# Preamble rescheduled: weight splitting, scaling and tail work redistributed over the scalar, vector, GpSimd and tensor engines

A Trainium2 kernel in raw Bass, reviewed for correctness before it was run.

## The reference

~~~python
import numpy as np
import jax
import jax.numpy as jnp
def _softmax(x, axis=-1):
    return jax.nn.softmax(x, axis=axis)
def _gelu(x):
    return jax.nn.gelu(x, approximate=True)
def _silu(x):
    return jax.nn.silu(x)
def _sigmoid(x):
    return jax.nn.sigmoid(x)
def _layernorm(x, axis=-1, eps=1e-05):
    m = jnp.mean(x, axis=axis, keepdims=True)
    v = jnp.var(x, axis=axis, keepdims=True)
    return (x - m) / jnp.sqrt(v + eps)
def _scatter_add(tgt, idx, src, axis=0):
    return tgt.at[idx].add(src)
def _segment_sum(src, seg, n):
    return jax.ops.segment_sum(src, seg, n)
kernel_name = 'mk_lm_tower_d1_tok_ids2048_r4_351864'
def setup_inputs(seed: int=0):
    np.random.seed(seed)
    _w = jnp.asarray
    def _rec_inputs():
        import jax
        import jax.numpy as jnp
        _rk = jax.random.key(seed)
        x = jax.random.randint(jax.random.fold_in(_rk, 1), (1, 2048), 0, 128, jnp.int32)
        return x
    x = _rec_inputs()
    def _L0_tok_setup():
        import jax, jax.numpy as jnp
        import numpy as np
        VOCAB = 128
        D_VIS = 512
        D_TXT = 512
        EPS = 1e-06
        VOCAB_OFFSET = 0
        def rms_norm(x, weight, eps):
            xf = x.astype(jnp.float32)
            var = jnp.mean(xf * xf, axis=-1, keepdims=True)
            normed = xf * jax.lax.rsqrt(var + eps)
            if weight is not None:
                normed = normed * weight.astype(jnp.float32)
            return normed.astype(x.dtype)
        key = jax.random.key(seed)
        k_ids, k_emb, k_w, k_proj = jax.random.split(key, 4)
        input_ids = jax.random.randint(k_ids, (8, 1024), 0, VOCAB, dtype=jnp.int64)
        emb_table = jax.random.normal(k_emb, (VOCAB, D_VIS), dtype=jnp.float32) * 0.02
        norm_weight = jnp.ones((D_VIS,), dtype=jnp.float32) + 0.01 * jax.random.normal(k_w, (D_VIS,), dtype=jnp.float32)
        proj_weight = jax.random.normal(k_proj, (D_TXT, D_VIS), dtype=jnp.float32) * 0.02
        return {'input_ids': input_ids, 'emb_table': emb_table, 'norm_weight': norm_weight, 'proj_weight': proj_weight}
    _L0_tok_all = _L0_tok_setup()
    _L0_tok_in = {k: v for k, v in _L0_tok_all.items() if k in ('emb_table', 'norm_weight', 'proj_weight')}
    del _L0_tok_all
    def _L0_attn_setup():
        import jax, jax.numpy as jnp
        import numpy as np
        D_MODEL = 512
        N_HEADS = 16
        HEAD_DIM = D_MODEL // N_HEADS
        B, T = (2, 512)
        key = jax.random.key(seed)
        ks = jax.random.split(key, 9)
        s = 0.02
        x = jax.random.normal(ks[0], (B, T, D_MODEL), dtype=jnp.float32)
        Wq = jax.random.normal(ks[1], (N_HEADS, D_MODEL, HEAD_DIM), dtype=jnp.float32) * s
        bq = jax.random.normal(ks[2], (N_HEADS, HEAD_DIM), dtype=jnp.float32) * s
        Wk = jax.random.normal(ks[3], (N_HEADS, D_MODEL, HEAD_DIM), dtype=jnp.float32) * s
        bk = jax.random.normal(ks[4], (N_HEADS, HEAD_DIM), dtype=jnp.float32) * s
        Wv = jax.random.normal(ks[5], (N_HEADS, D_MODEL, HEAD_DIM), dtype=jnp.float32) * s
        bv = jax.random.normal(ks[6], (N_HEADS, HEAD_DIM), dtype=jnp.float32) * s
        Wo = jax.random.normal(ks[7], (D_MODEL, D_MODEL), dtype=jnp.float32) * s
        bo = jax.random.normal(ks[8], (D_MODEL,), dtype=jnp.float32) * s
        return {'x': x, 'Wq': Wq, 'bq': bq, 'Wk': Wk, 'bk': bk, 'Wv': Wv, 'bv': bv, 'Wo': Wo, 'bo': bo}
    _L0_attn_all = _L0_attn_setup()
    _L0_attn_in = {k: v for k, v in _L0_attn_all.items() if k in ('Wq', 'bq', 'Wk', 'bk', 'Wv', 'bv', 'Wo', 'bo')}
    del _L0_attn_all
    def _L0_ffn_setup():
        import jax, jax.numpy as jnp
        import numpy as np
        HID = 512
        INTER = 2048
        NEXP = 8
        TOPK = 2
        EPS = 1e-05
        def _mock_fused_moe(x, selected_experts, routing_weights, expert_weight):
            y = jnp.einsum('bsh,hd->bsd', x, expert_weight)
            scale = routing_weights.sum(axis=-1, keepdims=True)
            return y * scale
        key = jax.random.key(seed)
        ks = jax.random.split(key, 6)
        s = lambda fan_in: 1.0 / np.sqrt(fan_in)
        return {'hidden_states': jax.random.normal(ks[0], (4, 1024, HID), dtype=jnp.float32), 'gate_w': jax.random.uniform(ks[1], (HID, NEXP), jnp.float32, -s(HID), s(HID)), 'up_w': jax.random.uniform(ks[2], (HID, INTER), jnp.float32, -s(HID), s(HID)), 'down_w': jax.random.uniform(ks[3], (INTER, HID), jnp.float32, -s(INTER), s(INTER)), 'expert_weight': jax.random.normal(ks[4], (HID, HID), dtype=jnp.float32), 'ln_gamma': jnp.ones((HID,), jnp.float32), 'ln_beta': jnp.zeros((HID,), jnp.float32)}
    _L0_ffn_all = _L0_ffn_setup()
    _L0_ffn_in = {k: v for k, v in _L0_ffn_all.items() if k in ('gate_w', 'up_w', 'down_w', 'expert_weight', 'ln_gamma', 'ln_beta')}
    del _L0_ffn_all
    return {'x': x, 'L0_tok_emb_table': _L0_tok_in['emb_table'], 'L0_tok_norm_weight': _L0_tok_in['norm_weight'], 'L0_tok_proj_weight': _L0_tok_in['proj_weight'], 'L0_attn_Wq': _L0_attn_in['Wq'], 'L0_attn_bq': _L0_attn_in['bq'], 'L0_attn_Wk': _L0_attn_in['Wk'], 'L0_attn_bk': _L0_attn_in['bk'], 'L0_attn_Wv': _L0_attn_in['Wv'], 'L0_attn_bv': _L0_attn_in['bv'], 'L0_attn_Wo': _L0_attn_in['Wo'], 'L0_attn_bo': _L0_attn_in['bo'], 'L0_ffn_gate_w': _L0_ffn_in['gate_w'], 'L0_ffn_up_w': _L0_ffn_in['up_w'], 'L0_ffn_down_w': _L0_ffn_in['down_w'], 'L0_ffn_expert_weight': _L0_ffn_in['expert_weight'], 'L0_ffn_ln_gamma': _L0_ffn_in['ln_gamma'], 'L0_ffn_ln_beta': _L0_ffn_in['ln_beta']}
def reference(x, L0_tok_emb_table, L0_tok_norm_weight, L0_tok_proj_weight, L0_attn_Wq, L0_attn_bq, L0_attn_Wk, L0_attn_bk, L0_attn_Wv, L0_attn_bv, L0_attn_Wo, L0_attn_bo, L0_ffn_gate_w, L0_ffn_up_w, L0_ffn_down_w, L0_ffn_expert_weight, L0_ffn_ln_gamma, L0_ffn_ln_beta):
    import jax
    import jax.numpy as jnp
    def _L0_tok_ref(input_ids, emb_table, norm_weight, proj_weight):
        import jax, jax.numpy as jnp
        import numpy as np
        VOCAB = 128
        D_VIS = 512
        D_TXT = 512
        EPS = 1e-06
        VOCAB_OFFSET = 0
        def rms_norm(x, weight, eps):
            xf = x.astype(jnp.float32)
            var = jnp.mean(xf * xf, axis=-1, keepdims=True)
            normed = xf * jax.lax.rsqrt(var + eps)
            if weight is not None:
                normed = normed * weight.astype(jnp.float32)
            return normed.astype(x.dtype)
        hard_emb = emb_table[input_ids - VOCAB_OFFSET]
        hard_emb_norm = rms_norm(hard_emb, norm_weight, EPS)
        proj = jnp.einsum('bsd,ed->bse', hard_emb_norm, proj_weight)
        return rms_norm(proj, None, EPS)
    def _L0_attn_ref(x, Wq, bq, Wk, bk, Wv, bv, Wo, bo):
        import jax, jax.numpy as jnp
        import numpy as np
        D_MODEL = 512
        N_HEADS = 16
        HEAD_DIM = D_MODEL // N_HEADS
        B, T = (2, 512)
        Bn, Tn, C = x.shape
        H, _, D = Wq.shape
        scale = D ** (-0.5)
        q = jnp.einsum('btc,hcd->bhtd', x, Wq) + bq[None, :, None, :]
        k = jnp.einsum('btc,hcd->bhtd', x, Wk) + bk[None, :, None, :]
        v = jnp.einsum('btc,hcd->bhtd', x, Wv) + bv[None, :, None, :]
        scores = jnp.einsum('bhtd,bhsd->bhts', q, k) * scale
        neg = jnp.finfo(scores.dtype).min
        causal = jnp.triu(jnp.full((Tn, Tn), neg, dtype=scores.dtype), k=1)
        probs = jax.nn.softmax(scores + causal, axis=-1)
        y = jnp.einsum('bhts,bhsd->bhtd', probs, v)
        y = y.transpose(0, 2, 1, 3).reshape(Bn, Tn, H * D)
        return y @ Wo + bo
    def _L0_ffn_ref(hidden_states, gate_w, up_w, down_w, expert_weight, ln_gamma, ln_beta):
        import jax, jax.numpy as jnp
        import numpy as np
        HID = 512
        INTER = 2048
        NEXP = 8
        TOPK = 2
        EPS = 1e-05
        def _mock_fused_moe(x, selected_experts, routing_weights, expert_weight):
            y = jnp.einsum('bsh,hd->bsd', x, expert_weight)
            scale = routing_weights.sum(axis=-1, keepdims=True)
            return y * scale
        residuals = hidden_states
        logits = jnp.einsum('bsh,he->bse', hidden_states, gate_w)
        routing_weights, selected_experts = jax.lax.top_k(logits, TOPK)
        h = jnp.einsum('bsh,hi->bsi', residuals, up_w)
        h = jnp.square(jax.nn.relu(h))
        shared_out = jnp.einsum('bsi,ih->bsh', h, down_w)
        moe_out = _mock_fused_moe(hidden_states, selected_experts, routing_weights, expert_weight)
        y = shared_out + moe_out
        mu = y.mean(axis=-1, keepdims=True)
        var = jnp.mean(jnp.square(y - mu), axis=-1, keepdims=True)
        return (y - mu) * jax.lax.rsqrt(var + EPS) * ln_gamma + ln_beta
    h = _L0_tok_ref(x, L0_tok_emb_table, L0_tok_norm_weight, L0_tok_proj_weight)
    h = h + _L0_attn_ref(_layernorm(h, axis=-1), L0_attn_Wq, L0_attn_bq, L0_attn_Wk, L0_attn_bk, L0_attn_Wv, L0_attn_bv, L0_attn_Wo, L0_attn_bo)
    h = h + _L0_ffn_ref(_layernorm(h, axis=-1), L0_ffn_gate_w, L0_ffn_up_w, L0_ffn_down_w, L0_ffn_expert_weight, L0_ffn_ln_gamma, L0_ffn_ln_beta)
    return h
_drawn_inputs = setup_inputs
def setup_inputs(seed=0):
    import zlib
    import numpy as np
    out = dict(_drawn_inputs(seed))
    spreads = {'L0_ffn_ln_gamma': (1.0, 0.2), 'L0_ffn_ln_beta': (0.0, 0.1)}
    factors = {'L0_tok_norm_weight': 24.455,
     'L0_attn_Wq': 8.0,
     'L0_attn_bq': 8.0,
     'L0_attn_Wk': 8.0,
     'L0_attn_bk': 64.0,
     'L0_attn_bv': 5.484,
     'L0_attn_bo': 2.849,
     'L0_ffn_up_w': 4.428,
     'L0_ffn_down_w': 3.903}
    for name, (base, spread) in spreads.items():
        noise = np.random.default_rng([zlib.crc32(name.encode()), seed]).standard_normal(out[name].shape)
        drawn = base * np.exp(spread * noise) if base else spread * noise
        out[name] = jnp.asarray(drawn.astype(out[name].dtype))
    for name, factor in factors.items():
        out[name] = (out[name] * factor).astype(out[name].dtype)
    return out
~~~

## The kernel before

This version passed the check below.

Parts that the change does not touch are left out, as marked.

~~~python
import concourse.bass as bass
from concourse import mybir
from contextlib import ExitStack
F32 = mybir.dt.float32
F16 = mybir.dt.float16
I32 = mybir.dt.int32
ALU = mybir.AluOpType
ACT = mybir.ActivationFunctionType
AX = mybir.AxisListType
ABSMAX = bass.bass_isa.ReduceOp.absmax
P = 128
SEQ = 2048
DM = 512
KC = DM // P
HEADS = 16
HD = DM // HEADS
INTER = 2048
IC = INTER // P
NEXP = 8
GT = 512
GROUPS = SEQ // GT
TILES = GT // P
HQ = HEADS // 4
UNITS = HQ * TILES
UBUF = 4
RING = 3
EXPERT_BANK = (0, 1, 0, 0)
TOP = 14
XSHIFT = 11
RSHIFT = 17
UP_SCALED, DN_SCALED = 1, 2
VAL_UNIT = 3
UP_BY_DVE = 2
EXPERT_UNIT = 13
DN_HIGH = (9, 10, 12, 13)
DN_SQUARES = (2, 5, 6, 7)
TINY = 1e-18
UNSEEN = 1e28
EPS_RMS = 1e-6
EPS_LN = 1e-5
def tower(nc, ids_col, emb, norm_w, proj_t, wq, wk, wv, bq, bk, bv, wo, bo, up, down, expert, gate, gamma, beta, out):
    ctx = ExitStack()
    with ctx:
        def sb(name, shape, dt):
            return ctx.enter_context(nc.sbuf_tensor(name, shape, dt))
        def sem(name):
            return ctx.enter_context(nc.semaphore(name))
        wo_hl = sb("wo_hl", [P, 2, KC, DM], F16)
        up_hl = sb("up_hl", [P, 2, KC, INTER], F16)
        ex_hl = sb("ex_hl", [P, 2, KC, DM], F16)
        dn_hl = sb("dn_hl", [P, 2, IC, DM], F16)
        gt_hl = sb("gt_hl", [P, 2, KC, NEXP], F16)
        sc_hl = sb("sc_hl", [P, 2, HEADS, P], F16)
        tk_hl = sb("tk_hl", [P, 2, DM], F16)
        oht = sb("oht", [P, SEQ], F16)
        lnc = sb("lnc", [P, SEQ // P, P], F32)
# ... lines 57 to 59 left out
        yt_hl = sb("yt_hl", [P, 2, HQ, GT], F16)
        rawu = sb("rawu", [P, KC * INTER], F32)
        tokr = rawu[:, 0:1024].rearrange("p (b n) -> p b n", b=2)
        xrow = rawu[:, 1024:2048].rearrange("p (b n) -> p b n", b=2)
        h1 = rawu[:, 2048:4096].rearrange("p (j n) -> p j n", j=TILES)
        h1b = rawu[:, 4096:6144].rearrange("p (j n) -> p j n", j=TILES)
        xt_hl = rawu[:, 6144:8192].bitcast(F16).rearrange("p (a k t) -> p a k t", a=2, k=KC)
        rawd = sb("rawd", [P, IC * DM], F32)
        relu = rawd[:, 0:1024].rearrange("p (b n) -> p b n", b=2)
        sqr = rawd[:, 1024:2048].rearrange("p (b n) -> p b n", b=2)
        y = rawd[:, 2048:4096].rearrange("p (j n) -> p j n", j=TILES)
        fin = rawd[:, 4096:5120].rearrange("p (b n) -> p b n", b=2)
# ... lines 72 to 126 left out
        mvx = sb("mvx", [P, TILES, 2], F32)
        vex = sb("vex", [P, TILES], F32)
        rsx = sb("rsx", [P, TILES], F32)
        bny = sb("bny", [P, TILES, 6], F32)
        mvy = sb("mvy", [P, TILES, 2], F32)
# ... lines 132 to 136 left out
        SC, TK, VL, WO, EX, GA, UP, DN = range(8)
        KO, KE, KY = range(3)
        bank = [ctx.enter_context(nc.psum_tensor(f"bank{i}", [P, 512], F32)) for i in range(8)]
        psY, psU, psS, psT = bank[0:4], bank[4:6], bank[6], bank[7]
        count_bank = bank[0:3] + [psS]
        ld = {n: sem("ld_" + n) for n in ("idc", "emb", "nw", "proj", "wq", "wk", "wv", "bqk", "bv", "bo",
                                          "wo", "up0", "up1", "up2", "up3", "gate", "ex", "dn", "gam")}
        s_iota, s_pool0, s_dve, s_act = sem("s_iota"), sem("s_pool0"), sem("s_dve"), sem("s_act")
        s_ohr, s_cnt, s_lnraw, s_unseen, s_lnc = (sem(n) for n in ("s_ohr", "s_cnt", "s_lnraw", "s_unseen", "s_lnc"))
        s_var0, s_rs0, s_row, s_rowT, s_colT, s_proj, s_psb = (sem(n) for n in (
            "s_var0", "s_rs0", "s_row", "s_rowT", "s_colT", "s_proj", "s_psb"))
        s_qkv, s_qk, s_tab, s_ohT, s_oht = sem("s_qkv"), sem("s_qk"), sem("s_tab"), sem("s_ohT"), sem("s_oht")
        s_tsum, s_upsc, s_dnsc, s_vsum, s_ssq, s_ams, s_ssw, s_amw = (sem(n) for n in ("s_tsum", "s_upsc", "s_dnsc", "s_vsum", "s_ssq", "s_ams", "s_ssw", "s_amw"))
        s_mx, s_am, s_scl = sem("s_mx"), sem("s_am"), sem("s_scl")
        s_hi, s_lo, s_val = sem("s_hi"), sem("s_lo"), sem("s_val")
        s_whi, s_wlo, s_uphi, s_uplo, s_dnhi, s_dnlo = (sem(n) for n in (
            "s_whi", "s_wlo", "s_uphi", "s_uplo", "s_dnhi", "s_dnlo"))
        s_scored, s_added, s_max, s_exp, s_rec, s_norm, s_trn, s_pt = (sem(n) for n in (
            "s_scored", "s_added", "s_max", "s_exp", "s_rec", "s_norm", "s_trn", "s_pt"))
        s_pv, s_yh, s_yl = sem("s_pv"), sem("s_yh"), sem("s_yl")
        s_tg, s_wo, s_tokr, s_h1, s_bn, s_agg, s_ve, s_rs, s_x, s_xt, s_xh, s_xl, s_h1b = (sem(n) for n in (
            "s_tg", "s_wo", "s_tokr", "s_h1", "s_bn", "s_agg", "s_ve", "s_rs", "s_x", "s_xt", "s_xh", "s_xl", "s_h1b"))
        s_gate, s_top, s_rout, s_up, s_relu, s_sq, s_sh, s_sl, s_dn, s_ex, s_moe = (sem(n) for n in (
            "s_gate", "s_top", "s_rout", "s_up", "s_relu", "s_sq", "s_sh", "s_sl", "s_dn", "s_ex", "s_moe"))
        s_dt, s_yev, s_bny, s_aggy, s_vey, s_rsy, s_nb, s_zn, s_zg, s_fin = (sem(n) for n in (
            "s_dt", "s_yev", "s_bny", "s_aggy", "s_vey", "s_rsy", "s_nb", "s_zn", "s_zg", "s_fin"))
        s_out = [sem("s_out0"), sem("s_out1")]
        def need(eng, s, value):
            if isinstance(value, int) and value <= 0:
# ... lines 166 to 171 left out
        def _(sp):
# ... lines 173 to 180 left out
            for k in range(2):
                load(rawu[:, k * INTER:(k + 1) * INTER], up[k * P:(k + 1) * P, :], f"up{k}")
            load(wq_sb, wq.rearrange("(k p) n -> p k n", p=P), "wq")
            load(bo_sb, bo.partition_broadcast(P), "bo")
# ... lines 185 to 207 left out
        def _(pool):
# ... lines 209 to 215 left out
            nc.gpsimd.memset(lnb[:, 1:2], -10 * UNSEEN).then_inc(s_pool0, 1)
            pool.wait_ge(s_pool0, 7)
            for m in (ident[:, :], identh):
                nc.gpsimd.affine_select(out=m, in_=m, compare_op=ALU.not_equal, fill=1.0, base=0,
                                        pattern=[[-1, P]], channel_multiplier=1).then_inc(s_pool0, 1)
            nc.gpsimd.affine_select(out=tri[:, :], in_=ones[:, :], compare_op=ALU.is_ge, fill=0.0, base=0,
                                    pattern=[[1, P]], channel_multiplier=-1).then_inc(s_pool0, 1)
            def rsqrt(dst, src, n):
                return nc.gpsimd.tensor_tensor(dst, src, half[:, 0:n], ALU.pow)
            def all_largest(dst, src, n):
                pool.wait_ge(s_mx, n)
                nc.gpsimd.partition_all_reduce(dst, src, P, ABSMAX).then_inc(s_am, 1)
            def token_norm(i):
                pool.wait_ge(s_var0, i + 1)
                rsqrt(stat[:, 1, i:i + 1], stat[:, 0, i:i + 1], 1).then_inc(s_rs0, 1)
            token_norm(0)
            pool.wait_ge(s_ohr, 1)
            tiles = [ohr[:, 4 * b:4 * b + 4, :].rearrange("p j v -> p (j v)") for b in range(3)]
            nc.gpsimd.tensor_tensor(ohr_sum[:, 0], tiles[0], tiles[1], ALU.add).then_inc(s_tsum, 1)
            pool.wait_ge(s_tsum, 1)
            nc.gpsimd.tensor_tensor(ohr_sum[:, 1], ohr_sum[:, 0], tiles[2], ALU.add).then_inc(s_tsum, 1)
            token_norm(1)
            token_norm(2)
            all_largest(am[:, UP:UP + 1], mx[:, UP:UP + 1], 1)
            all_largest(am[:, SC:TK + 1], mx[:, SC:TK + 1], 2)
            def up_low(k):
                raw = rawu[:, k * INTER:(k + 1) * INTER]
                pool.wait_ge(s_uphi, k + 1)
                if k >= UP_SCALED:
                    nc.gpsimd.tensor_tensor(raw, raw, scl[:, UP:UP + 1].broadcast_to([P, INTER]), ALU.mult).then_inc(s_upsc, 1)
                    pool.wait_ge(s_upsc, k - UP_SCALED + 1)
                nc.gpsimd.tensor_tensor(up_hl[:, 1, k], raw, up_hl[:, 0, k], ALU.subtract).then_inc(s_uplo, 1)
            up_low(0)
            up_low(1)
            pool.wait_ge(s_mx, 3)
            nc.gpsimd.partition_all_reduce(am[:, VL:VL + 1], mx[:, VL:VL + 1], P, ABSMAX).then_inc(s_amw, 1)
            nc.gpsimd.partition_all_reduce(am[:, GA:GA + 1], mx[:, GA:GA + 1], P, ABSMAX).then_inc(s_amw, 1)
            pool.wait_ge(s_ssw, 2)
            nc.gpsimd.partition_all_reduce(amw[:, :], ssw[:, :], P, ABSMAX).then_inc(s_amw, 1)
            pool.wait_ge(s_amw, 3)
            nc.gpsimd.tensor_tensor(am[:, WO:EX + 1], amw[:, :], root[:, 0:2], ALU.pow).then_inc(s_am, 1)
            for k in range(2, KC):
                up_low(k)
            def row_norm(j, g):
                pool.wait_ge(s_ve, g * TILES + j + 1)
                rsqrt(rsx[:, j:j + 1], vex[:, j:j + 1], 1).then_inc(s_rs, 1)
            row_norm(0, 0)
            pool.wait_ge(s_ssq, 4)
            nc.gpsimd.partition_all_reduce(ams[:, :], ssq[:, :], P, ABSMAX).then_inc(s_ams, 1)
            pool.wait_ge(s_ams, 1)
            nc.gpsimd.tensor_tensor(ams[:, 0:2], ams[:, 0:2], ams[:, 2:4], ALU.add).then_inc(s_ams, 1)
            pool.wait_ge(s_ams, 2)
            nc.gpsimd.tensor_tensor(ams[:, 0:1], ams[:, 0:1], ams[:, 1:2], ALU.add).then_inc(s_ams, 1)
            pool.wait_ge(s_ams, 3)
            nc.gpsimd.tensor_tensor(am[:, DN:DN + 1], ams[:, 0:1], root[:, 0:1], ALU.pow).then_inc(s_am, 1)
            def down_low(k):
                raw = rawd[:, k * 2048:(k + 1) * 2048]
                pool.wait_ge(s_dnhi, k + 1)
                if k >= DN_SCALED:
                    nc.gpsimd.tensor_tensor(raw, raw, scl[:, DN:DN + 1].broadcast_to([P, INTER]), ALU.mult).then_inc(s_dnsc, 1)
                    pool.wait_ge(s_dnsc, k - DN_SCALED + 1)
                nc.gpsimd.tensor_tensor(dn_hl[:, 1, 4 * k:4 * k + 4], raw.rearrange("p (k n) -> p k n", k=4),
                                        dn_hl[:, 0, 4 * k:4 * k + 4], ALU.subtract).then_inc(s_dnlo, 1)
            down_low(0)
            row_norm(1, 0)
            down_low(1)
            row_norm(2, 0)
            down_low(2)
            down_low(3)
            row_norm(3, 0)
            def row_norms(g):
                for j in range(TILES):
                    row_norm(j, g)
            def row_plus_beta(j, g):
                nc.gpsimd.tensor_tensor(h1b[:, j], h1[:, j], bet, ALU.add).then_inc(s_h1b, 1)
            def finish(j, g):
                pool.wait_ge(s_zn, g * TILES + j + 1)
                nc.gpsimd.tensor_tensor(y[:, j], y[:, j], gam, ALU.mult).then_inc(s_zg, 1)
                pool.wait_ge(s_zg, g * TILES + j + 1)
                pool.wait_ge(s_out[j % 2], g * (8 * TILES) + (j // 2 + 1) * 16)
                nc.gpsimd.tensor_tensor(fin[:, j % 2], y[:, j], h1b[:, j], ALU.add).then_inc(s_fin, 1)
            pool.wait_ge(ld["gam"], 32)
            pool.wait_ge(s_h1, TILES)
            for j in range(TILES):
                row_plus_beta(j, 0)
            with pool.Fori(0, GROUPS - 1) as g:
                row_norms(g + 1)
                pool.wait_ge(s_vey, g + 1)
                rsqrt(rsy[:, :], vey[:, :], TILES).then_inc(s_rsy, 1)
                pool.wait_ge(s_rsy, g + 1)
                nc.gpsimd.tensor_tensor(nbias[:, :], nmean[:, :], rsy[:, :], ALU.mult).then_inc(s_nb, 1)
                for j in range(TILES):
                    finish(j, g)
                    pool.wait_ge(s_fin, g * TILES + j + 1)
                    row_plus_beta(j, g + 1)
            for j in range(TILES):
                pool.wait_ge(s_vey, GROUPS + j)
                rsqrt(rsy[:, j:j + 1], vey[:, j:j + 1], 1).then_inc(s_rsy, 1)
        @block.scalar
        def _(act):
            def copy(dst, src, scale=None):
                if scale is None:
                    return nc.scalar.copy(dst, src)
                return nc.scalar.activation(dst, src, ACT.Copy, scale=scale)
            act.wait_ge(s_rowT, 1)
            copy(colT, psS[:, :]).then_inc(s_colT, 1)
            act.wait_ge(s_proj, 1)
            copy(tok[:, :], psT[:, :]).then_inc(s_psb, 1)
            def ln_counts(b):
                act.wait_ge(s_cnt, b + 1)
# ... lines 326 to 333 left out
            for b in range(2):
                act.wait_ge(s_ohT, b + 1)
                copy(oht[:, b * 1024:(b + 1) * 1024], psU[b][:, :].bitcast(F16)).then_inc(s_oht, 1)
            push_down(0)
            act.wait_ge(s_rowT, 2)
            copy(colT, psS[:, :]).then_inc(s_colT, 1)
            ln_counts(2)
            push_down(1)
            push_down(2)
            ln_counts(3)
            push_down(3)
            def row_squares(n, w, l):
                act.wait_ge(ld[l], 16)
                nc.scalar.activation(up_hl[:, 1, 2 + n], w.rearrange("p k n -> p (k n)"), ACT.Square,
                                     accum_out=ssw[:, n:n + 1]).then_inc(s_ssw, 1)
            def up_high(k):
                act.wait_ge(s_scl, 1)
                if k > UP_BY_DVE:
                    act.wait_ge(s_uphi, k)
                last = copy(up_hl[:, 0, k], rawu[:, k * INTER:(k + 1) * INTER], scl[:, UP:UP + 1])
                if k >= UP_SCALED:
                    last.then_inc(s_uphi, 1)
            def up_scaled(k):
                raw = rawu[:, k * INTER:(k + 1) * INTER]
                copy(raw, raw, scl[:, UP:UP + 1]).then_inc(s_uphi, 1)
            up_high(0)
            up_scaled(0)
            act.wait_ge(s_scl, 2)
            for j in range(4):
                copy(sc_hl[:, 0].rearrange("p (c j) v -> p c j v", j=4)[:, :, j, :],
                     bank[j][:, :].rearrange("p (c v) -> p c v", v=P), scl[:, SC:SC + 1]).then_inc(s_hi, 1)
            up_high(1)
            def output_high():
                act.wait_ge(s_scl, 3)
                copy(wo_hl[:, 0], raww, scl[:, WO:WO + 1]).then_inc(s_whi, 1)
            def expert_high():
                act.wait_ge(s_vsum, 1)
                copy(ex_hl[:, 0], rawe, scl[:, EX:EX + 1]).then_inc(s_whi, 1)
                copy(gt_hl[:, 0], rawg[:, :, :], scl[:, GA:GA + 1]).then_inc(s_whi, 1)
            def down_squares(k):
                act.wait_ge(ld["dn"], 16)
                nc.scalar.activation(dn_hl[:, 1, 4 * k:4 * k + 4].rearrange("p k n -> p (k n)"),
                                     rawd[:, k * 2048:(k + 1) * 2048], ACT.Square,
                                     accum_out=ssq[:, k:k + 1]).then_inc(s_ssq, 1)
            def exps(u, g):
                act.wait_ge(s_max, g * UNITS + u + 1)
                for h in range(4):
                    last = nc.scalar.activation(prob[:, u % UBUF, h, :], prob[:, u % UBUF, h, :], ACT.Exp,
                                                bias=nmax[:, u % UBUF, h:h + 1], accum_out=rsum[:, u % UBUF, h:h + 1])
                last.then_inc(s_exp, 1)
            def evac_probs_alone(u):
                act.wait_ge(s_trn, u + 1)
                copy(probT0[:, u % UBUF], psU[1][:, :].rearrange("p (h t) -> p h t", h=4)).then_inc(s_pt, 1)
            def evac_y_alone(j):
                act.wait_ge(s_pv, j + 1)
                act.wait_ge(s_wlo, 1)
                copy(yt_hl[:, 0, :, j * P:(j + 1) * P], (psT, psY[3])[j % 2][:, :].rearrange("p (q t) -> p q t", q=HQ)).then_inc(s_yh, 1)
            def evac_probs(u, g):
                q, j = u // TILES, u % TILES
                ps = psT
                act.wait_ge(s_trn, g * UNITS + u + 1)
                if q >= 2 and j == 0:
                    act.wait_ge(s_pv, g * HQ + q - 1)
                copy(probT[:, q % 2, :, j * P:(j + 1) * P],
                     ps[:, :].rearrange("p (h t) -> p h t", h=4)).then_inc(s_pt, 1)
            def evac_y(q, g):
                act.wait_ge(s_pv, g * HQ + q + 1)
                copy(yt_hl[:, 0, q], psT[:, :]).then_inc(s_yh, 1)
            def token_rows(j, g, ps=psS):
                act.wait_ge(s_tg, g * TILES + j + 1)
                if j >= 2:
                    act.wait_ge(s_h1, g * TILES + j - 1)
                copy(tokr[:, j % 2], ps[:, :], inv[:, TK:TK + 1]).then_inc(s_tokr, 1)
            def split_x(j, g, ps):
                act.wait_ge(s_xt, g * TILES + j + 1)
                copy(xt_hl[:, 0, :, j * P:(j + 1) * P],
                     ps[:, :].rearrange("p (k t) -> p k t", k=KC)).then_inc(s_xh, 1)
            def square(i, g):
# ... lines 412 to 419 left out
                if i >= RING:
                    act.wait_ge(s_dn, g * (IC - 1) + i - RING + 1)
                copy(sq_hl[:, i % RING, 0], sqr[:, i % 2]).then_inc(s_sh, 1)
            def shared_norm(j, g):
                act.wait_ge(s_nb, g + 1)
# ... lines 425 to 428 left out
            for u in range(UNITS):
# ... lines 430 to 434 left out
                    evac_y_alone(j)
                if step == 1 and j >= 1:
                    act.wait_ge(s_uplo, KC)
                    split_x(j - 1, 0, psU[0])
                if step == 2 and j >= 0:
                    act.wait_ge(s_uplo, 1)
                    token_rows(j, 0)
                if u == 0:
                    row_squares(0, raww, "wo")
                if u == 1:
                    row_squares(1, rawe, "ex")
                    copy(tk_hl[:, 0], tok[:, :], scl[:, TK:TK + 1]).then_inc(s_hi, 1)
                if u == 3:
                    output_high()
                if u == 4:
                    up_high(3)
                if u == EXPERT_UNIT:
                    expert_high()
                if u in DN_SQUARES:
                    down_squares(DN_SQUARES.index(u))
            evac_y_alone(TILES - 1)
            token_rows(TILES - 1, 0)
            split_x(TILES - 2, 0, psU[0])
            split_x(TILES - 1, 0, psU[0])
            act.wait_ge(s_dnlo, 4)
            with act.Fori(0, GROUPS - 1) as g:
                for i in range(IC):
                    square(i, g)
                    if i > TILES and i % TILES == 1:
                        evac_y(i // TILES - 1, g + 1)
                    exps(i, g + 1)
                    if i > 0:
                        evac_probs(i - 1, g + 1)
                evac_probs(UNITS - 1, g + 1)
# ... lines 469 to 481 left out
        def _(dve):
# ... lines 483 to 489 left out
            def wrap(ids_i, f, t):
                link(nc.vector.tensor_scalar(t, ids_i, 0.0, float(P), ALU.is_lt, ALU.mult))
                link(nc.vector.tensor_tensor(f, ids_i, t, ALU.add))
                link(nc.vector.tensor_scalar(f, f, float(P - 1), 0.0, ALU.min, ALU.max))
            def scales(a, b, n):
                dve.wait_ge(s_am, n)
                link(nc.vector.tensor_scalar(p2[:, a:b], am[:, a:b], 2.0 ** -100, 2.0 ** 100, ALU.max, ALU.min))
# ... lines 497 to 501 left out
                link(nc.vector.tensor_scalar(scl[:, a:b], scl[:, a:b], 2.0 ** (TOP - 1), None, ALU.mult))
                nc.vector.tensor_scalar(p2[:, a:b], scl[:, a:b], 1.0, None, ALU.mult).then_inc(s_scl, 1)
            def low(dst, src, high, col, s_high, s_low, n):
                dve.wait_ge(s_high, n)
                nc.vector.scalar_tensor_tensor(dst, src, scl[:, col:col + 1], high, ALU.mult,
# ... lines 507 to 535 left out
            link(nc.vector.bn_aggr(stat[:, 0, 4:6], bn0[:, :]))
            nc.vector.tensor_scalar(stat[:, 0, 2:3], stat[:, 0, 5:6], EPS_LN, None, ALU.add).then_inc(s_var0, 1)
            dve.wait_ge(s_rs0, 3)
            nc.vector.tensor_scalar(row, tok[:, :], stat[:, 0, 4:5], stat[:, 1, 2:3], ALU.subtract,
# ... lines 540 to 557 left out
            for m in range(KC):
                last = nc.vector.tensor_scalar(kT[:, m], psU[1][:, m * P:(m + 1) * P], bqk[:, 1, m:m + 1], None, ALU.add)
            last.then_inc(s_qk, 1)
            up_largest(3)
            largest(UP, mxs[:, :], AX.X).then_inc(s_mx, 1)
            dve.wait_ge(s_mx, 1)
            scales(UP, UP + 1, 1)
            dve.wait_ge(s_tab, 1)
            for j in range(4):
                link(nc.vector.tensor_reduce(mxs[:, j:j + 1], bank[j][:, :], AX.X, ALU.max, apply_absolute_value=True))
            largest(SC, mxs[:, :], AX.X).then_inc(s_mx, 1)
            scales(SC, TK + 1, 2)
            dve.wait_ge(s_qkv, 3)
            dve.wait_ge(ld["bv"], 16)
            nc.vector.tensor_tensor(val[:, :], psT[:, :], bv_sb, ALU.add).then_inc(s_vsum, 1)
            dve.wait_ge(ld["gate"], 16)
            link(largest(GA, rawg[:, :, :], AX.XY))
            for j in range(4):
                low(sc_hl[:, 1].rearrange("p (c j) v -> p c j v", j=4)[:, :, j, :],
                    bank[j][:, :].rearrange("p (c v) -> p c v", v=P),
                    sc_hl[:, 0].rearrange("p (c j) v -> p c j v", j=4)[:, :, j, :], SC, s_hi, s_lo, j + 1)
            dve.wait_ge(s_vsum, 1)
            largest(VL, val[:, :], AX.X).then_inc(s_mx, 1)
            def output_low():
                low(wo_hl[:, 1], raww, wo_hl[:, 0], WO, s_whi, s_wlo, 1)
            def expert_low():
                low(ex_hl[:, 1], rawe, ex_hl[:, 0], EX, s_whi, s_wlo, 2)
                low(gt_hl[:, 1], rawg[:, :, :], gt_hl[:, 0], GA, s_whi, s_wlo, 3)
            def undo_factors(which):
                if which == KO:
                    link(nc.vector.tensor_scalar(kap[:, KO:KO + 1], inv[:, VL:VL + 1], inv[:, WO:WO + 1], None, ALU.mult))
                    return
                link(nc.vector.tensor_scalar(kap[:, KE:KE + 1], inv[:, GA:GA + 1], inv[:, EX:EX + 1],
                                             2.0 ** (-2 * XSHIFT), ALU.mult, ALU.mult))
                link(nc.vector.tensor_scalar(kap[:, KY:KY + 1], inv[:, UP:UP + 1], 2.0 ** RSHIFT, None, ALU.mult))
                link(nc.vector.tensor_scalar(kap[:, KY:KY + 1], kap[:, KY:KY + 1], kap[:, KY:KY + 1], inv[:, DN:DN + 1],
                                             ALU.mult, ALU.mult))
            def down_high(k):
                raw = rawd[:, k * 2048:(k + 1) * 2048].rearrange("p (k n) -> p k n", k=4)
                last = nc.vector.tensor_scalar(dn_hl[:, 0, 4 * k:4 * k + 4], raw, scl[:, DN:DN + 1], None, ALU.mult)
                if k < DN_SCALED:
                    last = nc.vector.tensor_scalar(raw, raw, scl[:, DN:DN + 1], None, ALU.mult)
                last.then_inc(s_dnhi, 1)
            def carry_wait():
                nc.vector.tensor_copy(carrier[:, :], half[:, 0:1])
            def bias_and_max(u, g, ps=psS, tile=None):
                if tile is None:
                    tile = g * TILES + u % TILES
                dve.wait_ge(s_scored, g * UNITS + u + 1)
                need(dve, s_trn, g * UNITS + u + 1 - UBUF)
                nc.vector.scalar_tensor_tensor(
                    prob[:, u % UBUF], ps[:, :].rearrange("p (h v) -> p h v", h=4), inv[:, SC:SC + 1],
                    lnc[:, bass.ds(tile, 1), :].broadcast_to([P, 4, P]), ALU.mult, ALU.add).then_inc(s_added, 1)
                dve.wait_ge(s_added, g * UNITS + u + 1)
                nc.vector.tensor_reduce(nmax[:, u % UBUF], prob[:, u % UBUF], AX.X, ALU.max, negate=True).then_inc(s_max, 1)
# ... lines 613 to 618 left out
            def low_y(q, g):
                dve.wait_ge(s_yh, g * HQ + q + 1)
                nc.vector.tensor_tensor(yt_hl[:, 1, q], psT[:, :], yt_hl[:, 0, q], ALU.subtract).then_inc(s_yl, 1)
            def low_y_alone(j):
                dve.wait_ge(s_yh, j + 1)
                t = slice(j * P, (j + 1) * P)
                nc.vector.tensor_tensor(yt_hl[:, 1, :, t], (psT, psY[3])[j % 2][:, :].rearrange("p (q t) -> p q t", q=HQ),
                                        yt_hl[:, 0, :, t], ALU.subtract).then_inc(s_yl, 1)
            def residual(j, g, ps=psT):
# ... lines 628 to 638 left out
                nc.vector.tensor_scalar(vex[:, j:j + 1], mvx[:, j, 1:2], EPS_LN, 2.0 ** (-2 * XSHIFT), ALU.add,
                                        ALU.mult).then_inc(s_ve, 1)
            def layer_norm(j, g):
                dve.wait_ge(s_rs, g * TILES + j + 1)
                if j >= 2:
                    dve.wait_ge(s_xt, g * TILES + j - 1)
                nc.vector.tensor_scalar(xrow[:, j % 2], h1[:, j], mvx[:, j, 0:1], rsx[:, j:j + 1], ALU.subtract,
                                        ALU.mult).then_inc(s_x, 1)
            def low_x(j, g, ps):
                dve.wait_ge(s_xh, g * TILES + j + 1)
                c = slice(j * P, (j + 1) * P)
                nc.vector.tensor_tensor(xt_hl[:, 1, :, c], ps[:, :].rearrange("p (k t) -> p k t", k=KC),
                                        xt_hl[:, 0, :, c], ALU.subtract).then_inc(s_xl, 1)
            def routing(g):
                dve.wait_ge(s_gate, g + 1)
# ... lines 654 to 662 left out
            def low_square(i, g):
                dve.wait_ge(s_sh, g * IC + i + 1)
                nc.vector.tensor_tensor(sq_hl[:, i % RING, 1], sqr[:, i % 2], sq_hl[:, i % RING, 0],
                                        ALU.subtract).then_inc(s_sl, 1)
            def expert_rows(j, g, ps=None):
                if j == 0:
                    dve.wait_ge(s_rout, g + 1)
                dve.wait_ge(s_h1b, g * TILES + j + 1)
                dve.wait_ge(s_ex, g * TILES + j + 1)
                nc.vector.tensor_scalar(y[:, j], (ps or psU[EXPERT_BANK[j]])[:, :], rout[:, j:j + 1], None, ALU.mult).then_inc(s_moe, 1)
            def shared_rows(j, g):
                dve.wait_ge(s_dt, g * TILES + j + 1)
# ... lines 675 to 679 left out
            def shared_norm(g):
# ... lines 681 to 685 left out
                dve.wait_ge(s_aggy, g + 1)
                nc.vector.tensor_scalar(nmean[:, :], mvy[:, :, 0], -1.0, None, ALU.mult)
                nc.vector.tensor_scalar(vey[:, :], mvy[:, :, 1], EPS_LN, None, ALU.add).then_inc(s_vey, 1)
            def last_rows(j, g):
                shared_rows(j, g)
                dve.wait_ge(s_bny, g * TILES + j + 1)
                link(nc.vector.bn_aggr(mvy[:, j], bny[:, j]))
                nc.vector.tensor_scalar(vey[:, j:j + 1], mvy[:, j, 1:2], EPS_LN, None, ALU.add).then_inc(s_vey, 1)
                link(nc.vector.scalar_tensor_tensor(y[:, j], y[:, j], mvy[:, j, 0:1], gam, ALU.subtract, ALU.mult))
                dve.wait_ge(s_rsy, g + j + 1)
# ... lines 696 to 701 left out
            for u in range(UNITS):
                normalise(u, 0)
                if u < UNITS - 3:
                    bias_and_max(u + 3, 0, psY[(u + 3) % 2], (u + 3) // HQ)
                j, step = u // HQ - 1, u % HQ
                if step == 0 and j >= 1:
                    layer_norm(j - 1, 0)
                if step == 1 and j >= 0:
                    low_y_alone(j)
                if step == 2 and j >= 1:
                    low_x(j - 1, 0, psU[0])
                if u in (0, 1, 2):
                    counts_done(u + 1)
                if u == 0:
                    dve.wait_ge(s_uphi, UP_BY_DVE)
                    nc.vector.tensor_scalar(up_hl[:, 0, UP_BY_DVE], rawu[:, UP_BY_DVE * INTER:(UP_BY_DVE + 1) * INTER],
                                            scl[:, UP:UP + 1], None, ALU.mult).then_inc(s_uphi, 1)
                if u == 3:
                    scales(VL, GA + 1, 3)
                    nc.vector.tensor_scalar(val[:, :], val[:, :], scl[:, VL:VL + 1], None, ALU.mult).then_inc(s_val, 1)
                    undo_factors(KO)
                if u == 4:
                    low(tk_hl[:, 1], tok[:, :], tk_hl[:, 0], TK, s_hi, s_lo, 5)
                    output_low()
                if u == EXPERT_UNIT + 1:
                    expert_low()
                if step == 3 and j >= 0:
                    dve.wait_ge(s_uplo, 2)
                    residual(j, 0, psY[2])
                if u in DN_HIGH:
                    if u == DN_HIGH[0]:
                        scales(DN, DN + 1, 4)
                    down_high(DN_HIGH.index(u))
            layer_norm(TILES - 2, 0)
            low_y_alone(TILES - 1)
            low_x(TILES - 2, 0, psU[0])
            residual(TILES - 1, 0, psY[2])
            undo_factors(KE)
            layer_norm(TILES - 1, 0)
            low_x(TILES - 1, 0, psU[0])
            with dve.Fori(0, GROUPS - 1) as g:
                routing(g)
                for i in range(IC):
                    if i > 0:
                        normalise(i - 1, g + 1)
                    bias_and_max(i, g + 1)
                    if i > TILES and i % TILES == 1:
# ... lines 749 to 781 left out
        def _(pe):
# ... lines 783 to 814 left out
            for j in range(SEQ // P):
                c = slice((j % 8) * P, (j % 8 + 1) * P)
                last = nc.tensor.transpose(psU[j // 8][:, :].bitcast(F16)[:, c], ohr[:, j, :], identh)
                if j % 8 == 7:
                    last.then_inc(s_ohT, 1)
            pe.wait_ge(s_tsum, 1)
            counts(2, count_bank[2])
            token_columns(1)
            pe.wait_ge(s_colT, 2)
            pe.wait_ge(s_oht, 2)
            for i, w in enumerate((wq_sb, wk_sb)):
                pe.wait_ge(ld["wq" if i == 0 else "wk"], 16)
                for m in range(KC):
                    for k in range(KC):
                        last = mm(psU[i][:, m * P:(m + 1) * P], w[:, k, m * P:(m + 1) * P], colT[:, k],
                                  start=k == 0, stop=k == KC - 1)
                last.then_inc(s_qkv, 1)
            pe.wait_ge(s_tsum, 2)
            counts(3, count_bank[3])
            pe.wait_ge(s_qk, 2)
# ... lines 835 to 926 left out
            def gate_logits(g):
                pe.wait_ge(s_tokr, (g + 1) * TILES)
                for j in range(TILES):
                    pe.wait_ge(s_xl, g * TILES + j + 1)
                    c = slice(j * P, (j + 1) * P)
                    last = split_product(psS[:, j * NEXP:(j + 1) * NEXP], lambda a, k: xt_hl[:, a, k, c],
# ... lines 933 to 944 left out
            def down_chunk(i, g):
# ... lines 946 to 948 left out
                last.then_inc(s_dn, 1)
            def expert_product(j, g, ps=None):
                if ps is not None:
                    pe.wait_ge(s_moe, g * TILES + j)
                elif j < 2:
                    pe.wait_ge(s_relu, g * IC + IC - 1 + j)
                else:
                    pe.wait_ge(s_moe, g * TILES + 2 * j - 3)
                c = slice(j * P, (j + 1) * P)
                split_product((ps or psU[EXPERT_BANK[j]])[:, :], lambda a, k: xt_hl[:, a, k, c], lambda b, k: ex_hl[:, b, k], DM,
                              KC).then_inc(s_ex, 1)
            pe.wait_ge(s_lo, 4)
            for u in range(3):
                score_alone(u)
            for u in range(UNITS):
# ... lines 964 to 970 left out
                elif u > VAL_UNIT:
                    attend_alone(u - 1)
                j, step = u // HQ - 1, u % HQ
                if step == 0 and j >= 1:
                    transpose_rows(j - 1, 0, psU[0], (s_xl, j - 1))
                if step == 1 and j >= 0:
                    if j == 0:
                        pe.wait_ge(s_wlo, 1)
                        pe.wait_ge(s_lo, 5)
                    attention_out_alone(j)
                if step == 2 and j >= 0:
                    output_rows(j, psY[2], (2, 3))
            transpose_rows(TILES - 2, 0, psU[0], (s_xl, TILES - 2))
            attend_alone(UNITS - 1)
            attention_out_alone(TILES - 1)
            output_rows(TILES - 1, psY[2], (2, 3))
            transpose_rows(TILES - 1, 0, psU[0], (s_xl, TILES - 1))
            pe.wait_ge(s_wlo, 3)
            pe.wait_ge(s_uplo, KC)
            pe.wait_ge(s_dnlo, 4)
            with pe.Fori(0, GROUPS - 1) as g:
                gate_logits(g)
                for i in range(IC):
                    up_chunk(i, g)
                    if i > TILES and i % TILES == 1:
                        attend(i // TILES - 1, g + 1)
                    if i == 0:
                        pe.wait_ge(s_rout, g + 1)
# ... lines 999 to 1015 left out
                attention_out(3, g + 1)
                transpose_rows(1, g + 1, psU[1], (s_xl, g * TILES + TILES + 1))
                expert_product(3, g)
                transpose_rows(2, g + 1, psU[1], (s_xl, g * TILES + TILES + 2))
# ... lines 1020 to 1033 left out
def kernel(x, L0_tok_emb_table, L0_tok_norm_weight, L0_tok_proj_weight, L0_attn_Wq, L0_attn_bq, L0_attn_Wk,
# ... lines 1035 to 1053 left out
    for name, a in given.items():
        a = np.ascontiguousarray(a)
        arrays[f"in_{name}"] = a
        aps[name] = nc.dram_tensor(f"in_{name}", a.shape, mybir.dt.from_np(a.dtype), kind="ExternalInput").ap()
    out = nc.dram_tensor("out_rows", (SEQ, DM), F32, kind="ExternalOutput").ap()
# ... lines 1059 to 1062 left out
~~~

## The change

The change rebalances the start-up phase in which weights are scaled and split into high and low fp16 halves while the first token group runs attention. The vector engine takes over the last `up` chunk and the high half of `wo`. The scalar engine takes over half of the `down` chunks and the in-place scaling of one of them, tracked by a new semaphore `s_dnraw`. The squares of `down` and its scale are computed earlier, and the expert split moves behind the unit loop. The last tile's attention output goes ahead of the third tile's layer norm on the tensor and vector engines alike.

~~~diff
--- before.py
+++ after.py
@@ -29,12 +29,8 @@
 XSHIFT = 11
 RSHIFT = 17
 UP_SCALED, DN_SCALED = 1, 2
 VAL_UNIT = 3
-UP_BY_DVE = 2
-EXPERT_UNIT = 13
-DN_HIGH = (9, 10, 12, 13)
-DN_SQUARES = (2, 5, 6, 7)
 TINY = 1e-18
 UNSEEN = 1e28
 EPS_RMS = 1e-6
 EPS_LN = 1e-5
@@ -145,9 +141,9 @@
         s_ohr, s_cnt, s_lnraw, s_unseen, s_lnc = (sem(n) for n in ("s_ohr", "s_cnt", "s_lnraw", "s_unseen", "s_lnc"))
         s_var0, s_rs0, s_row, s_rowT, s_colT, s_proj, s_psb = (sem(n) for n in (
             "s_var0", "s_rs0", "s_row", "s_rowT", "s_colT", "s_proj", "s_psb"))
         s_qkv, s_qk, s_tab, s_ohT, s_oht = sem("s_qkv"), sem("s_qk"), sem("s_tab"), sem("s_ohT"), sem("s_oht")
-        s_tsum, s_upsc, s_dnsc, s_vsum, s_ssq, s_ams, s_ssw, s_amw = (sem(n) for n in ("s_tsum", "s_upsc", "s_dnsc", "s_vsum", "s_ssq", "s_ams", "s_ssw", "s_amw"))
+        s_tsum, s_upsc, s_dnsc, s_dnraw, s_vsum, s_ssq, s_ams, s_ssw, s_amw = (sem(n) for n in ("s_tsum", "s_upsc", "s_dnsc", "s_dnraw", "s_vsum", "s_ssq", "s_ams", "s_ssw", "s_amw"))
         s_mx, s_am, s_scl = sem("s_mx"), sem("s_am"), sem("s_scl")
         s_hi, s_lo, s_val = sem("s_hi"), sem("s_lo"), sem("s_val")
         s_whi, s_wlo, s_uphi, s_uplo, s_dnhi, s_dnlo = (sem(n) for n in (
             "s_whi", "s_wlo", "s_uphi", "s_uplo", "s_dnhi", "s_dnlo"))
@@ -253,35 +249,37 @@
             pool.wait_ge(s_ssw, 2)
             nc.gpsimd.partition_all_reduce(amw[:, :], ssw[:, :], P, ABSMAX).then_inc(s_amw, 1)
             pool.wait_ge(s_amw, 3)
             nc.gpsimd.tensor_tensor(am[:, WO:EX + 1], amw[:, :], root[:, 0:2], ALU.pow).then_inc(s_am, 1)
-            for k in range(2, KC):
-                up_low(k)
-            def row_norm(j, g):
-                pool.wait_ge(s_ve, g * TILES + j + 1)
-                rsqrt(rsx[:, j:j + 1], vex[:, j:j + 1], 1).then_inc(s_rs, 1)
-            row_norm(0, 0)
+            up_low(2)
             pool.wait_ge(s_ssq, 4)
             nc.gpsimd.partition_all_reduce(ams[:, :], ssq[:, :], P, ABSMAX).then_inc(s_ams, 1)
             pool.wait_ge(s_ams, 1)
             nc.gpsimd.tensor_tensor(ams[:, 0:2], ams[:, 0:2], ams[:, 2:4], ALU.add).then_inc(s_ams, 1)
             pool.wait_ge(s_ams, 2)
             nc.gpsimd.tensor_tensor(ams[:, 0:1], ams[:, 0:1], ams[:, 1:2], ALU.add).then_inc(s_ams, 1)
             pool.wait_ge(s_ams, 3)
             nc.gpsimd.tensor_tensor(am[:, DN:DN + 1], ams[:, 0:1], root[:, 0:1], ALU.pow).then_inc(s_am, 1)
+            up_low(3)
             def down_low(k):
                 raw = rawd[:, k * 2048:(k + 1) * 2048]
                 pool.wait_ge(s_dnhi, k + 1)
-                if k >= DN_SCALED:
+                if k < DN_SCALED:
+                    pool.wait_ge(s_dnraw, k + 1)
+                else:
                     nc.gpsimd.tensor_tensor(raw, raw, scl[:, DN:DN + 1].broadcast_to([P, INTER]), ALU.mult).then_inc(s_dnsc, 1)
                     pool.wait_ge(s_dnsc, k - DN_SCALED + 1)
                 nc.gpsimd.tensor_tensor(dn_hl[:, 1, 4 * k:4 * k + 4], raw.rearrange("p (k n) -> p k n", k=4),
                                         dn_hl[:, 0, 4 * k:4 * k + 4], ALU.subtract).then_inc(s_dnlo, 1)
+            def row_norm(j, g):
+                pool.wait_ge(s_ve, g * TILES + j + 1)
+                rsqrt(rsx[:, j:j + 1], vex[:, j:j + 1], 1).then_inc(s_rs, 1)
+            row_norm(0, 0)
             down_low(0)
+            down_low(1)
             row_norm(1, 0)
-            down_low(1)
+            down_low(2)
             row_norm(2, 0)
-            down_low(2)
             down_low(3)
             row_norm(3, 0)
             def row_norms(g):
                 for j in range(TILES):
@@ -347,10 +345,8 @@
                 nc.scalar.activation(up_hl[:, 1, 2 + n], w.rearrange("p k n -> p (k n)"), ACT.Square,
                                      accum_out=ssw[:, n:n + 1]).then_inc(s_ssw, 1)
             def up_high(k):
                 act.wait_ge(s_scl, 1)
-                if k > UP_BY_DVE:
-                    act.wait_ge(s_uphi, k)
                 last = copy(up_hl[:, 0, k], rawu[:, k * INTER:(k + 1) * INTER], scl[:, UP:UP + 1])
                 if k >= UP_SCALED:
                     last.then_inc(s_uphi, 1)
             def up_scaled(k):
@@ -362,20 +358,28 @@
             for j in range(4):
                 copy(sc_hl[:, 0].rearrange("p (c j) v -> p c j v", j=4)[:, :, j, :],
                      bank[j][:, :].rearrange("p (c v) -> p c v", v=P), scl[:, SC:SC + 1]).then_inc(s_hi, 1)
             up_high(1)
-            def output_high():
+            def expert_high():
                 act.wait_ge(s_scl, 3)
-                copy(wo_hl[:, 0], raww, scl[:, WO:WO + 1]).then_inc(s_whi, 1)
-            def expert_high():
+                act.wait_ge(s_whi, 1)
                 act.wait_ge(s_vsum, 1)
                 copy(ex_hl[:, 0], rawe, scl[:, EX:EX + 1]).then_inc(s_whi, 1)
                 copy(gt_hl[:, 0], rawg[:, :, :], scl[:, GA:GA + 1]).then_inc(s_whi, 1)
             def down_squares(k):
                 act.wait_ge(ld["dn"], 16)
                 nc.scalar.activation(dn_hl[:, 1, 4 * k:4 * k + 4].rearrange("p k n -> p (k n)"),
                                      rawd[:, k * 2048:(k + 1) * 2048], ACT.Square,
                                      accum_out=ssq[:, k:k + 1]).then_inc(s_ssq, 1)
+            def down_scaled(k):
+                raw = rawd[:, k * 2048:(k + 1) * 2048]
+                act.wait_ge(s_dnhi, k + 1)
+                act.wait_ge(s_dnraw, k)
+                copy(raw, raw, scl[:, DN:DN + 1]).then_inc(s_dnraw, 1)
+            def down_high(k):
+                act.wait_ge(s_dnhi, k)
+                copy(dn_hl[:, 0, 4 * k:4 * k + 4].rearrange("p k n -> p (k n)"), rawd[:, k * 2048:(k + 1) * 2048],
+                     scl[:, DN:DN + 1]).then_inc(s_dnhi, 1)
             def exps(u, g):
                 act.wait_ge(s_max, g * UNITS + u + 1)
                 for h in range(4):
                     last = nc.scalar.activation(prob[:, u % UBUF, h, :], prob[:, u % UBUF, h, :], ACT.Exp,
@@ -443,17 +447,16 @@
                     row_squares(0, raww, "wo")
                 if u == 1:
                     row_squares(1, rawe, "ex")
                     copy(tk_hl[:, 0], tok[:, :], scl[:, TK:TK + 1]).then_inc(s_hi, 1)
-                if u == 3:
-                    output_high()
-                if u == 4:
-                    up_high(3)
-                if u == EXPERT_UNIT:
-                    expert_high()
-                if u in DN_SQUARES:
-                    down_squares(DN_SQUARES.index(u))
+                if 2 <= u < 6:
+                    down_squares(u - 2)
+                if u == 8:
+                    down_scaled(1)
+                if u in (9, 10):
+                    down_high(u - 7)
             evac_y_alone(TILES - 1)
+            expert_high()
             token_rows(TILES - 1, 0)
             split_x(TILES - 2, 0, psU[0])
             split_x(TILES - 1, 0, psU[0])
             act.wait_ge(s_dnlo, 4)
@@ -577,8 +580,14 @@
                     bank[j][:, :].rearrange("p (c v) -> p c v", v=P),
                     sc_hl[:, 0].rearrange("p (c j) v -> p c j v", j=4)[:, :, j, :], SC, s_hi, s_lo, j + 1)
             dve.wait_ge(s_vsum, 1)
             largest(VL, val[:, :], AX.X).then_inc(s_mx, 1)
+            def up_high(k):
+                dve.wait_ge(s_uphi, k)
+                nc.vector.tensor_scalar(up_hl[:, 0, k], rawu[:, k * INTER:(k + 1) * INTER], scl[:, UP:UP + 1], None,
+                                        ALU.mult).then_inc(s_uphi, 1)
+            def output_high():
+                nc.vector.tensor_scalar(wo_hl[:, 0], raww, scl[:, WO:WO + 1], None, ALU.mult).then_inc(s_whi, 1)
             def output_low():
                 low(wo_hl[:, 1], raww, wo_hl[:, 0], WO, s_whi, s_wlo, 1)
             def expert_low():
                 low(ex_hl[:, 1], rawe, ex_hl[:, 0], EX, s_whi, s_wlo, 2)
@@ -593,12 +602,12 @@
                 link(nc.vector.tensor_scalar(kap[:, KY:KY + 1], kap[:, KY:KY + 1], kap[:, KY:KY + 1], inv[:, DN:DN + 1],
                                              ALU.mult, ALU.mult))
             def down_high(k):
                 raw = rawd[:, k * 2048:(k + 1) * 2048].rearrange("p (k n) -> p k n", k=4)
-                last = nc.vector.tensor_scalar(dn_hl[:, 0, 4 * k:4 * k + 4], raw, scl[:, DN:DN + 1], None, ALU.mult)
-                if k < DN_SCALED:
-                    last = nc.vector.tensor_scalar(raw, raw, scl[:, DN:DN + 1], None, ALU.mult)
-                last.then_inc(s_dnhi, 1)
+                nc.vector.tensor_scalar(dn_hl[:, 0, 4 * k:4 * k + 4], raw, scl[:, DN:DN + 1], None, ALU.mult).then_inc(s_dnhi, 1)
+            def down_scaled(k):
+                raw = rawd[:, k * 2048:(k + 1) * 2048]
+                nc.vector.tensor_scalar(raw, raw, scl[:, DN:DN + 1], None, ALU.mult).then_inc(s_dnraw, 1)
             def carry_wait():
                 nc.vector.tensor_copy(carrier[:, :], half[:, 0:1])
             def bias_and_max(u, g, ps=psS, tile=None):
                 if tile is None:
@@ -712,29 +721,33 @@
                     low_x(j - 1, 0, psU[0])
                 if u in (0, 1, 2):
                     counts_done(u + 1)
                 if u == 0:
-                    dve.wait_ge(s_uphi, UP_BY_DVE)
-                    nc.vector.tensor_scalar(up_hl[:, 0, UP_BY_DVE], rawu[:, UP_BY_DVE * INTER:(UP_BY_DVE + 1) * INTER],
-                                            scl[:, UP:UP + 1], None, ALU.mult).then_inc(s_uphi, 1)
-                if u == 3:
+                    up_high(2)
+                if u == 2:
                     scales(VL, GA + 1, 3)
                     nc.vector.tensor_scalar(val[:, :], val[:, :], scl[:, VL:VL + 1], None, ALU.mult).then_inc(s_val, 1)
                     undo_factors(KO)
+                if u == 3:
+                    low(tk_hl[:, 1], tok[:, :], tk_hl[:, 0], TK, s_hi, s_lo, 5)
+                    output_high()
                 if u == 4:
-                    low(tk_hl[:, 1], tok[:, :], tk_hl[:, 0], TK, s_hi, s_lo, 5)
                     output_low()
-                if u == EXPERT_UNIT + 1:
-                    expert_low()
+                if u == 5:
+                    up_high(3)
+                if u == 6:
+                    scales(DN, DN + 1, 4)
+                    down_high(0)
+                if u == 7:
+                    down_high(1)
+                if u == 8:
+                    down_scaled(0)
                 if step == 3 and j >= 0:
                     dve.wait_ge(s_uplo, 2)
                     residual(j, 0, psY[2])
-                if u in DN_HIGH:
-                    if u == DN_HIGH[0]:
-                        scales(DN, DN + 1, 4)
-                    down_high(DN_HIGH.index(u))
+            low_y_alone(TILES - 1)
             layer_norm(TILES - 2, 0)
-            low_y_alone(TILES - 1)
+            expert_low()
             low_x(TILES - 2, 0, psU[0])
             residual(TILES - 1, 0, psY[2])
             undo_factors(KE)
             layer_norm(TILES - 1, 0)
@@ -979,11 +992,11 @@
                         pe.wait_ge(s_lo, 5)
                     attention_out_alone(j)
                 if step == 2 and j >= 0:
                     output_rows(j, psY[2], (2, 3))
-            transpose_rows(TILES - 2, 0, psU[0], (s_xl, TILES - 2))
             attend_alone(UNITS - 1)
             attention_out_alone(TILES - 1)
+            transpose_rows(TILES - 2, 0, psU[0], (s_xl, TILES - 2))
             output_rows(TILES - 1, psY[2], (2, 3))
             transpose_rows(TILES - 1, 0, psU[0], (s_xl, TILES - 1))
             pe.wait_ge(s_wlo, 3)
             pe.wait_ge(s_uplo, KC)
~~~

## The check

The check is the build for the chip, then a run in the instruction-level simulator with its race detector on. The run must end, and the outputs must be finite and agree with the reference within bounds. The ways it can end:

A. it passes
B. a data race: two accesses to the same memory (SBUF, PSUM or DRAM) that nothing orders, a PSUM bank conflict among them
C. a semaphore race: a wait that different increments can meet, or an increment or clear that is not ordered with a wait and can change what the wait sees
D. deadlock or hang: instructions wait on each other for ever, whether the build finds the cycle, the simulator stops, or the run times out
E. NaN or inf turns up in an output or on the way
F. wrong values: finite, but they differ from the reference by more than the check allows
G. a read of memory that was never written or still holds another tile's data, or an access out of bounds
H. the build refuses the kernel: no space, an operand or instruction that the hardware rules do not allow, or a check of the builder such as low-precision accumulation
I. the chip stops the program with an error

## The review, before the run

**Shared counters, the riskiest part.** Four of the semaphores that the change touches are incremented by two engines, so each handover needs a wait.
- `s_uphi`: ACT brings it to 1 (`up_scaled(0)`) and 2 (`up_high(1)`). DVE waits `dve.wait_ge(s_uphi, k)` with k=2 and k=3, giving 3 and 4. Pool's `up_low(k)` waits k+1.
- `s_whi`: DVE's `output_high` gives 1. ACT's `expert_high` waits `act.wait_ge(s_whi, 1)` before giving 2 and 3. `low` waits 1, 2 and 3.
- `s_dnhi`: DVE gives 1 at u=6 and 2 at u=7. ACT's `down_high` waits 2, then 3, giving 3 and 4.
- `s_dnraw`: DVE gives 1 at u=8. ACT's `down_scaled(1)` waits `s_dnhi` 2 and `s_dnraw` 1, then gives 2.

No wait can be met by the wrong increment.

**In-place scaling of `rawd`.**
- Chunk 0 is read by ACT's squares, then by DVE's `down_high(0)`, and is overwritten by DVE. The squares reach DVE through `s_ssq` 4, Pool, `s_am` 4 and `scales(DN, DN + 1, 4)`.
- Chunk 1 is overwritten by ACT after `s_dnhi` 2, so DVE's read is finished.
- Chunks 2 and 3 are overwritten by Pool after `s_dnhi` 3 and 4.
- Pool reads chunks 0 and 1 only after `pool.wait_ge(s_dnraw, k + 1)`.
- ACT's use of `scl[:, DN]` is covered by `s_dnhi` 2, which follows DVE's `scales`.

**Scratch.** `row_squares` writes `up_hl[:, 1, 2]` and `[:, 1, 3]`; Pool passes `s_ssw` 2 before `up_low(2)` and `up_low(3)`. `down_squares` writes `dn_hl[:, 1]`; Pool passes `s_ssq` 4 before any `down_low`.

**Deadlock, walked by unit.**
- DVE u=2 waits `s_am` 3. Pool needs `s_uphi` 2, `s_mx` 3 and `s_ssw` 2, all available by the end of ACT u=1.
- DVE u=3 waits `s_hi` 5, met at ACT u=1.
- DVE u=6 waits `s_am` 4. Pool needs `s_uphi` 3 (DVE u=0) and `s_ssq` 4 (ACT u=5). ACT u=5 needs `s_wlo` 1, from DVE u=4.
- Pool's `up_low(3)` needs DVE u=5. `row_norm(0, 0)` needs the residual at DVE u=7. Layer norm 0 at DVE u=8 waits for that row norm, and only then comes `down_scaled(0)`. Pool asks for `s_dnraw` after the row norm, so no cycle forms.
- ACT u=8 waits for DVE's `down_scaled(0)`. DVE needs `exps(8)`, which must come earlier in ACT's order.
- `row_norm(1, 0)` sits behind `down_low(1)`, whose inputs are complete at ACT u=8. DVE needs it at u=12.
- Tail: PE `attend_alone(15)`, ACT `evac_y_alone(3)`, DVE `low_y_alone(3)`, PE `attention_out_alone(3)`, then the transpose of row 2. DVE's `expert_low` needs only ACT's `expert_high`, which directly follows `evac_y_alone`. ACT's `token_rows(3)` precedes `split_x(2)` and needs neither `low_x(2)` nor `residual(3)`.

**PSUM.** `psU[0]` is still guarded by `(s_xl, TILES - 2)`, met by `low_x(1)` at u=14. `psY[3]` is released through `s_yl`. No bank gets a new user.

**Later reuse.** ACT's writes to `xt_hl` wait `s_uplo` KC. `yt_hl` writes wait `s_wlo` 1, which DVE's `output_high` precedes. PE waits `s_wlo` 3 and `s_dnlo` 4 before the loop. The later `expert_low` still precedes layer norm 3. ACT's last `split_x` depends on that norm, so buffers reused inside the loop remain ordered.

**Builder and numerics.** The new semaphore tuple has nine names for nine targets. Shapes match the former operations. Both engines compute in fp32 internally, and the high and low products use the same `scl` column as before.

**Least trusted place.** The omitted alias definitions and SP load waits could rely on the old order of `expert_low` before layer norm 2, or on later `dn_hl` writes. The visible waits give no sign of this.

Chances: A 87%, B 5%, C 2%, D 3%, E 0.5%, F 1%, G 0.5%, H 0.9%, I 0.1%.

Forecast: A

## The result

The version passed the check.

## Why

The version passed. The explanation below is read from the code. None of the slips named here was run.

**Handover of shared counters.** `s_uphi`, `s_whi`, `s_dnhi` and `s_dnraw` each get increments from two engines.
- `s_uphi`: ACT gives 1 and 2. DVE's `dve.wait_ge(s_uphi, k)` with k = 2 and 3 precedes increments 3 and 4.
- `s_whi`: DVE gives 1, and `act.wait_ge(s_whi, 1)` precedes 2 and 3.
- `s_dnhi`: DVE gives 1 and 2, then ACT's `act.wait_ge(s_dnhi, k)` with k = 2 and 3 precedes 3 and 4.
- `s_dnraw`: `act.wait_ge(s_dnraw, k)` with k = 1 holds ACT's scaling behind DVE's increment.

Without that last wait, ACT could give the first increment. Pool's wait for 1 could then be met while chunk 0 is still unscaled. That would be a semaphore race (not run).

**In-place writes to `rawd`.** Previously, one increment of `s_dnhi` followed both the high half and the scaling of chunks 0 and 1. Now they are separate, so `down_low` adds `pool.wait_ge(s_dnraw, k + 1)`. ACT overwrites chunk 1 only after `act.wait_ge(s_dnhi, k + 1)`, the value 2 that shows DVE's read of that chunk is done. Dropping Pool's wait would leave its read of chunk 0 unordered with DVE's write (not run). ACT's wait on `s_dnhi` has a second cover: `s_dnraw` 1 comes from `down_scaled(0)`, which follows `down_high(1)` in DVE's order.

**Position of `row_norm(0, 0)`.** Pool's order has two constraints here.
- It must follow the `am[:, DN:DN + 1]` step. On DVE, `scales(DN, DN + 1, 4)` is at u=6. `residual(0, ...)` needs step 3 and j = 0, and 7 // 4 - 1 = 0, 7 % 4 = 3, so it is at u=7. In its old place, Pool would wait at `row_norm(0, 0)` for `s_ve` 1 ahead of the `s_am` increment. DVE would wait for `s_am` 4 ahead of the residual. Each would hold the other (not run). The old code had `scales(DN, ...)` at u=9, after the residual.
- It must precede `down_low(0)`. On DVE, `layer_norm(0, 0)` is at u=8 (8 // 4 - 1 = 1, step 0), ahead of `down_scaled(0)` in the same trip. With Pool's order reversed, Pool would wait for `s_dnraw` 1 and DVE for `s_rs` 1 (not run).

**Tail.** DVE now runs `low_y_alone(TILES - 1)` before `layer_norm(TILES - 2, 0)`, and PE runs `attend_alone` and `attention_out_alone` before `transpose_rows(TILES - 2, ...)`. If only DVE had been changed, PE would stand at the transpose waiting for row 2, which follows `low_y_alone` on DVE. `low_y_alone` would wait for `s_yh` 4, ACT for `s_pv` 4, and PE's `attend_alone` would be behind the transpose (not run). This assumes that `transpose_rows` waits for the normalised row and that `attend_alone(UNITS - 1)` gives `s_pv` 4; neither body is printed.

`expert_low` closes no cycle in its new place, because ACT's `expert_high` directly follows `evac_y_alone(TILES - 1)`, ahead of `token_rows` and `split_x`.

**Values.** The low half subtracts the stored high half, so rounding in the high half is carried into the low half whichever engine made it. The scale column is the same as before.

The evidence does not settle how much time was saved. Nor does the pass say how much slack each wait has.

## On a chip

The simulator pass shows neither timing nor a chip run, so the gain from moving work between engines is open. The Trainium skill's VectorE page says a same-engine read after write can be stale on trn2 without a semaphore; DVE's pair on chunk 0, the read in `down_high(0)` and the later write in `down_scaled(0)`, which stood back to back in the version before, runs the other way, and nothing shown measures that order on a chip.

## The review in hindsight

The review was right. The deciding step was the walk by unit together with Pool's order. It found that DVE at u=6 waits for `s_am` 4, for which Pool needs `s_uphi` 3 and `s_ssq` 4, and that "Pool asks for `s_dnraw` after the row norm, so no cycle forms". It also counted `s_uphi`, `s_whi`, `s_dnhi` and `s_dnraw` increment by increment.

One weakness is that it states the new order as free of cycles without saying why `row_norm(0, 0)` had to leave its old place. `scales(DN, DN + 1, 4)` moved from u=9 to u=6, across the residual at u=7, and this makes the Pool move necessary. Comparing the two versions at that point would have shown it.

The claim that `exps(8)` comes earlier in ACT's order than `down_scaled(1)` was asserted, not derived from a quoted line. The pass agrees with it.

## What to carry to other kernels

When a wait moves earlier on one engine, list what it now precedes there, and check that the engine which satisfies it does not wait first for one of those later steps. When one increment that covered two writes is split, give the second write its own counter and make sure that every reader that needs both writes is ordered after both. When two engines increment one counter and a wait takes a partial count, order each handover, as here on `s_dnraw` with a wait for the other engine's last value.
